# A change to a kernel

A Trainium2 kernel in raw Bass. Each change is traced through the code before it is run; then its result is given, and at the end why.

## The inputs

From the reference program:

~~~python
kernel_name = 'mk_flamingo_gated_d1_seqx_r4_48e99e'
~~~

The reference program's inputs, by name, type and shape:

~~~text
x: float32 [4, 1024, 256]
ctx_1024: float32 [4, 77, 256]
_lenS2: int32 [4]
g_xattn: float32 [1]
g_ffn: float32 [1]
L0_xattn_W: float32 [256, 256]
L0_xattn_b: float32 [256]
L0_ffn_router_w: float32 [8, 256]
L0_ffn_w_gate: float32 [8, 512, 256]
L0_ffn_w_up: float32 [8, 512, 256]
L0_ffn_w_down: float32 [8, 256, 512]
~~~

## The kernel

This version passes the check below.

~~~python
import concourse.bass as bass
from concourse import mybir
from contextlib import ExitStack
F32 = mybir.dt.float32
F32R = mybir.dt.float32r
BF16 = mybir.dt.bfloat16
I32 = mybir.dt.int32
U32 = mybir.dt.uint32
ALU = mybir.AluOpType
ACT = mybir.ActivationFunctionType
AX = mybir.AxisListType
P = 128
BATCH, SEQ, D = 4, 1024, 256
CTX = 77
NE, HID, TOPK = 8, 512, 2
N = BATCH * SEQ
DC, HC = D // P, HID // P
G = 4
GROUPS = N // (G * P)
HALF = GROUPS // 2
NT = N // P
QT = SEQ // P
KR = 96
OW = D + NE
EPS = 1e-5
MASKED = -float(2 ** 100)
REGION = N + P
TILES = (TOPK * N - NE) // P + NE
SPARE = TILES - TOPK * N // P
ROW = D + 1 + NE
TOK, CW = D, D + 1
XR = 8
TURNS = (TILES - 2) // XR
DOWN = 2 * HID
HALVES, HW = DC, DOWN + HC // DC * D
CUTS = 4
PIECE = HALVES * HW // CUTS
EARLY = 6
def moe_flamingo(nc, x, xT, ctx_rows, ctxT, lens, g_x, g_f, w_rows, wT, b_row, b_col, router, weights, out):
    sorted_rows = nc.dram_tensor("sorted_rows", (NE * REGION + SPARE * P, ROW), F32, kind="Internal").ap()
    es = ExitStack()
    with es:
        def sb(name, shape, dt=F32, stack=es):
            return stack.enter_context(nc.sbuf_tensor(name, shape, dt))
        def pb(name, shape, stack):
            return stack.enter_context(nc.psum_tensor(name, shape, F32))
        def sem(name):
            return es.enter_context(nc.semaphore(name))
        ident = sb("ident", [P, P])
        gates = sb("gates", [P, 2])
        tile_expert = sb("tile_expert", [1, TILES], I32)
        tile_row = sb("tile_row", [1, TILES], I32)
        pad_row = sb("pad_row", [1, NE], I32)
        skewed = sb("skewed", [1, 1], I32)
        pad_tile = sb("pad_tile", [P, ROW])
        lo = ExitStack()
        raw = [sb(f"raw{h}", [P, NE, HW], F32, lo) for h in range(HALVES)]
        lo.close()
        w_low = [sb(f"w_low{h}", [P, NE * HW], F32R) for h in range(HALVES)]
        w_high0 = sb("w_high0", [P, NE * HW], F32R)
        a = ExitStack()
        xg = sb("xg", [P, 4 * G, D], F32, a)
        xTg = sb("xTg", [P, 2, DC, G * P], F32, a)
        pay = sb("pay", [P, 2, G, ROW], F32, a)
        kr = sb("kr", [KR, BATCH, D], F32, a)
        krT = sb("krT", [P, BATCH, DC, KR], F32, a)
        ctxT_sb = sb("ctxT_sb", [P, DC, BATCH * CTX], F32, a)
        w_sb = sb("w_sb", [P, DC, D], F32, a)
        wT_sb = sb("wT_sb", [P, DC, OW], F32, a)
        brow = sb("brow", [1, OW], F32, a)
        bcol = sb("bcol", [P, DC], F32, a)
        ones_row = sb("ones_row", [1, CTX], F32, a)
        vw = sb("vw", [CTX, BATCH, OW], F32, a)
        kst = sb("kst", [KR, BATCH, 6], F32, a)
        kmv = sb("kmv", [KR, BATCH, 2], F32, a)
        lens_i = sb("lens_i", [P, BATCH], I32, a)
        lens_f = sb("lens_f", [P, BATCH], F32, a)
        graw = sb("graw", [P, 2], F32, a)
        kpos = sb("kpos", [P, CTX], F32, a)
        qpos = sb("qpos", [P, QT], F32, a)
        kmask = sb("kmask", [P, BATCH * CTX], F32, a)
        qmask = sb("qmask", [P, NT], F32, a)
        tri = sb("tri", [P, P], BF16, a)
        ones = sb("ones", [P, P], BF16, a)
        iota_e = sb("iota_e", [P, NE], F32, a)
        region = sb("region", [P, NE], F32, a)
        tok = sb("tok", [P, NT], I32, a)
        st1 = sb("st1", [P, G, 6], F32, a)
        mv1 = sb("mv1", [P, G, 2], F32, a)
        sm = sb("sm", [P, 2, G, CTX], F32, a)
        mx = sb("mx", [P, G], F32, a)
        ve = sb("ve", [P, 2, 2 * G], F32, a)
        lnv = sb("lnv", [P, 2 * G], F32, a)
        rt0 = sb("rt0", [P, 2 * G], F32, a)
        rt0sq = sb("rt0sq", [P, 2 * G], F32, a)
        rt0v = sb("rt0v", [P, 2 * G], F32, a)
        rt0c = sb("rt0c", [P, 2 * G], F32, a)
        rt = sb("rt", [P, 2, 2 * G], F32, a)
        nb = sb("nb", [P, 2, G], F32, a)
        sr = sb("sr", [P, 2, G, NE], F32, a)
        ex = sb("ex", [P, 2, G, CTX], F32, a)
        rs = sb("rs", [P, 2, G], F32, a)
        eT = sb("eT", [CTX, G * P], F32, a)
        rg = sb("rg", [P, G], F32, a)
        rgt = sb("rgt", [P, G], F32, a)
        lg0 = sb("lg0", [P, G, NE], F32, a)
        lg1 = sb("lg1", [P, G, NE], F32, a)
        lg = sb("lg", [P, G, NE], F32, a)
        st2 = sb("st2", [P, G, 6], F32, a)
        mv2 = sb("mv2", [P, G, 2], F32, a)
        rstd2 = sb("rstd2", [P, 2, G], F32, a)
        nmr2 = sb("nmr2", [P, 2, G], F32, a)
        m8 = sb("m8", [P, G, NE], F32, a)
        mi = sb("mi", [P, G, NE], U32, a)
        oh = sb("oh", [P, TOPK, G, NE], F32, a)
        picks = sb("picks", [P, G, NE], BF16, a)
        npicks = sb("npicks", [P, NE], F32, a)
        carry = sb("carry", [P, NE], BF16, a)
        dl = sb("dl", [P, G], F32, a)
        ed = sb("ed", [P, G], F32, a)
        ed1 = sb("ed1", [P, G], F32, a)
        rw = sb("rw", [P, G], F32, a)
        wk = sb("wk", [P, TOPK, G], F32, a)
        cw = sb("cw", [P, TOPK, G, NE], F32, a)
        place = sb("place", [P, G, NE], F32, a)
        po = sb("po", [P, TOPK, G, NE], F32, a)
        slot = sb("slot", [P, 2, TOPK, G], I32, a)
        need = sb("need", [1, NE], F32, a)
        start = sb("start", [1, NE], F32, a)
        skew_f = sb("skew_f", [1, 1], F32, a)
        soon = sb("soon", [1, NE], F32, a)
        J = sb("J", [1, TILES], F32, a)
        cnt = sb("cnt", [1, NE], F32, a)
        nti = sb("nti", [1, NE], I32, a)
        nts = sb("nts", [1, NE], I32, a)
        ntf = sb("ntf", [1, NE], F32, a)
        cum = sb("cum", [1, NE], F32, a)
        one8 = sb("one8", [1, NE], F32, a)
        past = sb("past", [1, TILES, NE], F32, a)
        pastn = sb("pastn", [1, TILES, NE], F32, a)
        tex = sb("tex", [1, TILES], F32, a)
        before = sb("before", [1, TILES], F32, a)
        rel = sb("rel", [1, TILES], F32, a)
        rel128 = sb("rel128", [1, TILES], F32, a)
        S = pb("S", [P, 2, 512], a)
        ET = pb("ET", [P, 512], a)
        R = pb("R", [P, 512], a)
        O = pb("O", [P, G, 512], a)
        a.close()
        w_high = [w_high0, sb("w_high1", [P, NE * HW], F32R)]
        xt = sb("xt", [P, XR, ROW])
        xtT = sb("xtT", [P, 2, 2, D], F32R)
        hid = sb("hid", [P, HID])
        hT = sb("hT", [P, 2, HID], F32R)
        y = sb("y", [P, 2, D])
        XT = pb("XT", [P, 2, 512], es)
        GT = pb("GT", [P, 512], es)
        UP = pb("UP", [P, 512], es)
        HT = pb("HT", [P, 512], es)
        Y = pb("Y", [P, 2, 512], es)
        kr_zeroed = sem("kr_zeroed")
        small_loaded = sem("small_loaded")
        pool_consts = sem("pool_consts")
        pads_ready = sem("pads_ready")
        setup_steps = sem("setup_steps")
        keys_centred = sem("keys_centred")
        krT_ready = sem("krT_ready")
        krT_copied = sem("krT_copied")
        wr_ready = sem("wr_ready")
        wr_copied = sem("wr_copied")
        vw_ready = sem("vw_ready")
        vw_copied = sem("vw_copied")
        gates_ready = sem("gates_ready")
        raw_loaded = sem("raw_loaded")
        raw_late = sem("raw_late")
        dve_steps = sem("dve_steps")
        var_ready = sem("var_ready")
        ln_ready = sem("ln_ready")
        rsqrt_ready = sem("rsqrt_ready")
        scores_ready = sem("scores_ready")
        scores_free = sem("scores_free")
        negmax_ready = sem("negmax_ready")
        exp_ready = sem("exp_ready")
        expT_ready = sem("expT_ready")
        expT_copied = sem("expT_copied")
        attn_ready = sem("attn_ready")
        attn_used = sem("attn_used")
        bias2_ready = sem("bias2_ready")
        rows_normed = sem("rows_normed")
        gap_ready = sem("gap_ready")
        gap_exp_ready = sem("gap_exp_ready")
        picks_ready = sem("picks_ready")
        ranks_ready = sem("ranks_ready")
        slots_ready = sem("slots_ready")
        counts_ready = sem("counts_ready")
        table_steps = sem("table_steps")
        tables_ready = sem("tables_ready")
        pads_written = sem("pads_written")
        tileT_ready = sem("tileT_ready")
        tile_high = sem("tile_high")
        tile_low = sem("tile_low")
        gate_ready = sem("gate_ready")
        silu_ready = sem("silu_ready")
        up_ready = sem("up_ready")
        hidden_ready = sem("hidden_ready")
        hiddenT_ready = sem("hiddenT_ready")
        hidden_high = sem("hidden_high")
        hidden_low = sem("hidden_low")
        down_ready = sem("down_ready")
        y_ready = sem("y_ready")
        y_added = sem("y_added")
        weight_high = sem("weight_high")
        weight_low = sem("weight_low")
        passed_sp = sem("passed_sp")
        passed_pool = sem("passed_pool")
        passed_dve = sem("passed_dve")
        x_loaded = [sem(f"x_loaded{i}") for i in range(2)]
        xT_loaded = [sem(f"xT_loaded{i}") for i in range(2)]
        x2_stored = [sem(f"x2_stored{i}") for i in range(2)]
        scattered = [sem(f"scattered{i}") for i in range(2)]
        tile_loaded = [sem(f"tile_loaded{i}") for i in range(XR)]
        SCATTERED0 = 16 * TOPK * G
        X2_STORED0 = 16
        NORMED0 = 2
        Y_READY0 = 2
        Y_ADDED0 = 16 * 2
        SMALL = 16 * (BATCH + 9)
        STEPS = 26
        def turns(eng, turn):
            with eng.Fori(0, HALF - 1) as i:
                turn(2 * i, 0, i, 2)
                turn(2 * i + 1, 1, i, 2)
            turn(GROUPS - 2, 0, HALF - 1, 1)
            turn(GROUPS - 1, 1, HALF - 1, 0)
        def slot_of(r, i):
            return (i % 2) * (2 * G) + r * G
        block = es.enter_context(nc.Block())
        @block.sync
        def _(sp):
            x_v = x.rearrange("(n p) d -> p n d", p=P)
            out_v = out[0:N, :].rearrange("(n p) d -> p n d", p=P)
            xT_v = xT.rearrange("(c p) n -> p c n", p=P)
            def load_x(g, r, i):
                sp.dma_start(xg[:, bass.ds(slot_of(r, i), G)], x_v[:, bass.ds(g * G, G), :]).then_inc(x_loaded[r], 16)
            def load_xT(g, r):
                sp.dma_start(xTg[:, r], xT_v[:, :, bass.ds(g * (G * P), G * P)]).then_inc(xT_loaded[r], 16)
            def load_weights(e, done):
                for h in range(HALVES):
                    sp.dma_start(raw[h][:, bass.ds(e, 1), :].rearrange("p e n -> p (e n)"),
                                 weights[bass.ds(e, 1), :, h].rearrange("e p n -> p (e n)")).then_inc(done, 16)
            def small(dst, src):
                sp.dma_start(dst, src).then_inc(small_loaded, 16)
            sp.sem_inc(x2_stored[0], X2_STORED0)
            sp.sem_inc(x2_stored[1], X2_STORED0)
            sp.sem_inc(rows_normed, NORMED0)
            sp.wait_ge(kr_zeroed, 1)
            small(kr[0:CTX, :, :], ctx_rows.rearrange("b k d -> k b d"))
            for b in range(BATCH):
                small(kr[CTX:CTX + NE, b, :], router)
            small(graw[:, 0:1], g_x.to_broadcast([P, 1]))
            small(graw[:, 1:2], g_f.to_broadcast([P, 1]))
            small(lens_i[:], lens.to_broadcast([P, BATCH]))
            small(w_sb[:], w_rows.rearrange("(c p) d -> p c d", p=P))
            small(bcol[:], b_col)
            small(ctxT_sb[:], ctxT.rearrange("(c p) k -> p c k", p=P))
            small(wT_sb[:, :, 0:D], wT.rearrange("(c p) d -> p c d", p=P))
            small(brow[0:1, 0:D], b_row)
            for g in range(2):
                load_x(g, g, 0)
                load_xT(g, g)
            def turn(k, r, i, behind):
                if behind > 1:
                    sp.wait_ge(var_ready, k + 1)
                    sp.wait_ge(x2_stored[r], 16 * i + X2_STORED0)
                    sp.wait_ge(rows_normed, k - 1 + NORMED0)
                    load_x(k + 2, r, i + 1)
                    sp.wait_ge(scores_ready, k + 1)
                    sp.sem_inc(passed_sp)
                    load_xT(k + 2, r)
                sp.wait_ge(attn_used, k + 1)
                sp.sem_inc(passed_sp)
                sp.dma_start(out_v[:, bass.ds(k * G, G), :], xg[:, bass.ds(slot_of(r, i), G)]).then_inc(x2_stored[r], 16)
                if behind > 1:
                    load_weights(k, raw_loaded)
            turns(sp, turn)
            for e in range(EARLY, NE):
                load_weights(e, raw_late)
            sp.wait_ge(tables_ready, 1)
            for e in range(NE):
                at = sp.value_load(pad_row[0:1, e:e + 1], min_val=0, max_val=NE * REGION - P)
                sp.dma_start(sorted_rows[bass.ds(at, P), :], pad_tile[:]).then_inc(pads_written, 16)
            sp.wait_ge(pads_written, 16 * NE)
            for r in range(2):
                sp.wait_ge(scattered[r], SCATTERED0 + 16 * TOPK * G * HALF)
                sp.wait_ge(x2_stored[r], 16 * HALF + X2_STORED0)
            sp.wait_ge(y_added, Y_ADDED0)
            def load_tile(j, s):
                at = sp.value_load(tile_row[0:1, bass.ds(j, 1)], min_val=0,
                                   max_val=NE * REGION + (SPARE - 1) * P)
                sp.dma_start(xt[:, s], sorted_rows[bass.ds(at, P), :]).then_inc(tile_loaded[s], 16)
            for s in range(XR):
                load_tile(s, s)
            with sp.Fori(1, TILES // XR) as i:
                for s in range(XR):
                    sp.wait_ge(y_added, 16 * (XR * i + s - XR + 1) + Y_ADDED0)
                    load_tile(XR * i + s, s)
            for j in range(TILES // XR * XR, TILES):
                sp.wait_ge(y_added, 16 * (j - XR + 1) + Y_ADDED0)
                load_tile(j, j % XR)
            sp.wait_ge(y_added, 16 * TILES + Y_ADDED0)
        @block.gpsimd
        def _(pool):
            nc.gpsimd.memset(ident[:], 1.0)
            nc.gpsimd.memset(tri[:], 1.0)
            nc.gpsimd.memset(ones[:], 1.0)
            nc.gpsimd.memset(pad_tile[:], 0.0)
            nc.gpsimd.memset(one8[:], 1.0).then_inc(pool_consts, 1)
            pool.wait_ge(pool_consts, 1)
            nc.gpsimd.affine_select(out=ident[:], in_=ident[:], pattern=[[-1, P]], compare_op=ALU.is_equal,
                                    fill=0.0, base=0, channel_multiplier=1)
            nc.gpsimd.affine_select(out=tri[:], in_=tri[:], pattern=[[1, P]], compare_op=ALU.is_gt,
                                    fill=0.0, base=0, channel_multiplier=-1)
            for ramp, step, count, by_partition in ((kpos, 1, CTX, 0), (qpos, P, QT, 1), (iota_e, 1, NE, 0),
                                                    (region, REGION, NE, 0), (J, 1, TILES, 0), (tok, P, NT, 1),
                                                    (need, CUTS, NE, 0)):
                nc.gpsimd.iota(ramp[:], [[step, count]], base=2 if ramp is need else 0,
                               channel_multiplier=by_partition,
                               allow_small_or_imprecise_dtypes=True).then_inc(pool_consts, 1)
            nc.gpsimd.iota(pad_tile[:, TOK:TOK + 1].bitcast(I32), [[1, 1]], base=N,
                           channel_multiplier=1).then_inc(pads_ready, 1)
            pool.wait_ge(pads_ready, 1)
            spare = sorted_rows[NE * REGION:, :].rearrange("(k p) c -> p k c", p=P)
            for r, tiles in enumerate(((0, SPARE // 2), (SPARE // 2, SPARE))):
                count = tiles[1] - tiles[0]
                nc.gpsimd.dma_start(spare[:, tiles[0]:tiles[1], :],
                                    pad_tile[:].unsqueeze(1).to_broadcast([P, count, ROW])
                                    ).then_inc(scattered[r], SCATTERED0)
            nc.gpsimd.dma_start(out[N:N + P, :], pad_tile[:, 0:D]).then_inc(y_added, Y_ADDED0)
            def turn(k, r, i, behind):
                pool.wait_ge(rows_normed, k + 1 + NORMED0)
                pool.wait_ge(slots_ready, k + 1)
                pool.sem_inc(passed_pool)
                for t in range(G):
                    for e in range(TOPK):
                        nc.gpsimd.indirect_dma_start(
                            out=sorted_rows,
                            out_offset=bass.IndirectOffsetOnAxis(ap=slot[:, r, e, t:t + 1], axis=0),
                            in_=pay[:, r, t, :], in_offset=None).then_inc(scattered[r], 16)
            turns(pool, turn)
            def add(j, s):
                pool.wait_ge(y_ready, j + 1 + Y_READY0)
                pool.wait_ge(y_added, 16 * j + Y_ADDED0)
                pool.sem_inc(passed_pool)
                nc.gpsimd.indirect_dma_start(
                    out=out, out_offset=bass.IndirectOffsetOnAxis(ap=xt[:, s, TOK:TOK + 1].bitcast(I32), axis=0),
                    in_=y[:, s % 2, :], in_offset=None, compute_op=ALU.add).then_inc(y_added, 16)
            with pool.Fori(0, TILES // XR) as i:
                for s in range(XR):
                    add(XR * i + s, s)
            for j in range(TILES // XR * XR, TILES):
                add(j, j % XR)
        @block.scalar
        def _(act):
            act.sem_inc(y_ready, Y_READY0)
            act.wait_ge(small_loaded, SMALL)
            nc.scalar.activation(gates[:], graw[:], ACT.Tanh).then_inc(gates_ready, 1)
            nc.scalar.preload_act_table_set("natural_log_exp_and_others")
            for b in range(BATCH):
                act.wait_ge(krT_ready, b + 1)
                nc.scalar.copy(krT[:, b], O[:, b, 0:DC * KR].rearrange("p (c k) -> p c k", c=DC)).then_inc(krT_copied, 1)
            act.wait_ge(wr_ready, 1)
            nc.scalar.copy(brow[0:1, D:OW], R[0:1, 0:NE])
            nc.scalar.copy(wT_sb[:, :, D:OW], ET[:, 0:DC * NE].rearrange("p (c k) -> p c k", c=DC)).then_inc(wr_copied, 1)
            for b in range(BATCH):
                act.wait_ge(vw_ready, b + 1)
                nc.scalar.copy(vw[:, b], O[0:CTX, b, 0:OW]).then_inc(vw_copied, 1)
            def inverse_sqrt(k, r):
                act.wait_ge(var_ready, k + 3)
                nc.scalar.activation(lnv[:], ve[:, r], ACT.Ln).then_inc(ln_ready, 1)
                act.wait_ge(ln_ready, k + 3)
                nc.scalar.activation(rt0[:], lnv[:], ACT.Exp, scale=-0.5).then_inc(rsqrt_ready, 1)
            def exponentials(g, r):
                act.wait_ge(negmax_ready, g + 1)
                for t in range(G):
                    last = nc.scalar.activation(ex[:, r, t], sm[:, r, t], ACT.Exp, bias=nb[:, r, t:t + 1],
                                                scale=rt[:, r, t:t + 1], accum_out=rs[:, r, t:t + 1])
                last.then_inc(exp_ready, 1)
            def copy_expT(g):
                act.wait_ge(expT_ready, g + 1)
                nc.scalar.copy(eT[:], ET[0:CTX, :]).then_inc(expT_copied, 1)
            for g in range(2):
                inverse_sqrt(g - 2, g)
                exponentials(g, g)
                copy_expT(g)
            def turn(k, r, i, behind):
                def norm(t):
                    rows = xg[:, bass.ds(slot_of(r, i) + t, 1), :].rearrange("p t d -> p (t d)")
                    return nc.scalar.activation(pay[:, r, t, 0:D], rows, ACT.Identity,
                                                bias=nmr2[:, r, t:t + 1], scale=rstd2[:, r, t:t + 1])
                inverse_sqrt(k, r)
                if behind > 1:
                    exponentials(k + 2, r)
                act.wait_ge(gap_ready, k + 1)
                nc.scalar.activation(ed[:], dl[:], ACT.Exp).then_inc(gap_exp_ready, 1)
                act.wait_ge(bias2_ready, k + 1)
                act.wait_ge(scattered[r], 16 * TOPK * G * i + SCATTERED0)
                norm(0)
                norm(1)
                if behind > 1:
                    copy_expT(k + 2)
                norm(2)
                norm(3)
                nc.scalar.copy(pay[:, r, :, TOK].bitcast(I32), tok[:, bass.ds(k * G, G)]).then_inc(rows_normed, 1)
            turns(act, turn)
            def cut_high(e, h, at, size):
                return nc.scalar.copy(w_high[h][:, bass.ds(e * HW + at, size)],
                                      raw[h][:, bass.ds(e, 1), at:at + size].rearrange("p e n -> p (e n)"))
            def cut_all_high(e):
                for h in range(HALVES):
                    last = cut_high(e, h, 0, HW)
                last.then_inc(weight_high, 1)
            act.wait_ge(raw_loaded, 16 * HALVES * EARLY)
            cut_all_high(0)
            def tile_highs(j, s):
                act.wait_ge(tileT_ready, j + 1)
                nc.scalar.copy(xtT[:, s % 2, 0], XT[:, s % 2, 0:D]).then_inc(tile_high, 1)
            def silu(j, s):
                act.wait_ge(gate_ready, j + 1)
                nc.scalar.activation(hid[:], GT[:], ACT.Silu).then_inc(silu_ready, 1)
            def hidden_highs(j):
                act.wait_ge(hiddenT_ready, j + 1)
                nc.scalar.copy(hT[:, 0], HT[:]).then_inc(hidden_high, 1)
            def weigh(j, s, e):
                act.wait_ge(down_ready, j + 1)
                act.wait_ge(y_added, 16 * (j - 1) + Y_ADDED0)
                nc.scalar.mul(y[:, s % 2], Y[:, s % 2, 0:D], xt[:, s, bass.ds(e + CW, 1)]).then_inc(y_ready, 1)
            act.wait_ge(tables_ready, 1)
            is_skewed = act.value_load(skewed[:], min_val=0, max_val=1)
            with act.If(is_skewed == 1):
                act.wait_ge(raw_late, 16 * HALVES * (NE - EARLY))
                for e in range(1, NE):
                    cut_all_high(e)
            tile_highs(0, 0)
            tile_highs(1, 1)
            silu(0, 0)
            def turn(j, s, after=2, piece_of=None):
                hidden_highs(j)
                e = act.value_load(tile_expert[0:1, bass.ds(j, 1)], min_val=0, max_val=NE - 1)
                if after > 0:
                    silu(j + 1, s + 1)
                if after > 1:
                    tile_highs(j + 2, s + 2)
                if piece_of is not None:
                    with act.If(is_skewed == 0):
                        at = s % CUTS * PIECE
                        cut_high(piece_of, at // HW, at % HW, PIECE).then_inc(weight_high, 1)
                weigh(j, s, e)
            act.wait_ge(raw_late, 16 * HALVES * (NE - EARLY))
            with act.Fori(0, NE // 2 - 1) as i:
                for s in range(XR):
                    turn(XR * i + s, s, piece_of=2 * i + 1 + s // CUTS)
            for s in range(XR):
                turn(XR * (NE // 2 - 1) + s, s, piece_of=NE - 1 if s < CUTS else None)
            with act.Fori(NE // 2, TURNS) as i:
                for s in range(XR):
                    turn(XR * i + s, s)
            for j in range(TURNS * XR, TILES):
                turn(j, j % XR, TILES - 1 - j)
        @block.vector
        def _(dve):
            tt, ts, stt = nc.vector.tensor_tensor, nc.vector.tensor_scalar, nc.vector.scalar_tensor_tensor
            def per_expert(v):
                return v.unsqueeze(2).to_broadcast([P, G, NE])
            def per_tile(v):
                return v.unsqueeze(1).to_broadcast([P, G, NE])
            nc.vector.memset(kr[:], 0.0).then_inc(kr_zeroed, 1)
            nc.vector.memset(carry[:], 0.0)
            nc.vector.memset(ve[:], 1.0)
            nc.vector.memset(ones_row[:], 1.0).then_inc(setup_steps, 1)
            dve.wait_ge(setup_steps, 1)
            dve.wait_ge(small_loaded, SMALL)
            for b in range(BATCH):
                last = nc.vector.bn_stats(kst[:, b], kr[:, b])
            last.then_inc(setup_steps, 1)
            dve.wait_ge(setup_steps, 2)
            for b in range(BATCH):
                last = nc.vector.bn_aggr(kmv[:, b], kst[:, b])
            last.then_inc(setup_steps, 1)
            dve.wait_ge(setup_steps, 3)
            for b in range(BATCH):
                ts(kr[:, b], kr[:, b], kmv[:, b, 0:1], None, ALU.subtract).then_inc(keys_centred, 1)
            nc.vector.tensor_copy(lens_f[:], lens_i[:]).then_inc(setup_steps, 1)
            dve.wait_ge(setup_steps, 4)
            dve.wait_ge(pool_consts, 8)
            for b in range(BATCH):
                ts(kmask[:, b * CTX:(b + 1) * CTX], kpos[:], lens_f[:, b:b + 1], MASKED, ALU.is_ge, ALU.mult)
                last = ts(qmask[:, b * QT:(b + 1) * QT], qpos[:], lens_f[:, b:b + 1], None, ALU.is_ge)
            last.then_inc(setup_steps, 1)
            dve.wait_ge(setup_steps, 5)
            dve.wait_ge(gates_ready, 1)
            base = [0, 0]
            def mark(ins):
                base[1] += 1
                ins.then_inc(dve_steps, 1)
                return base[1]
            def after(step):
                dve.wait_ge(dve_steps, base[0] + step)
            def rows(r, i, t):
                return xg[:, bass.ds(slot_of(r, i) + t, 1), :].rearrange("p t d -> p (t d)")
            def statistics(st, r, i):
                for t in range(G):
                    last = nc.vector.bn_stats(st[:, t], rows(r, i, t))
                return last
            def aggregates(mv, st):
                dve.sem_inc(passed_dve)
                for t in range(G):
                    last = nc.vector.bn_aggr(mv[:, t], st[:, t])
                return last
            def variances(out_, mv):
                return ts(out_, mv[:, :, 1], EPS, float(D), ALU.add, ALU.mult)
            def masked_scores(g, q, b):
                dve.wait_ge(scores_ready, g + 1)
                for t in range(G):
                    last = stt(out=sm[:, q, t], in0=kmask[:, bass.ds(b * CTX, CTX)],
                               scalar=qmask[:, bass.ds(g * G + t, 1)],
                               in1=S[:, q, t * KR:t * KR + CTX], op0=ALU.mult, op1=ALU.add)
                return last
            def router_part(q):
                nc.vector.tensor_copy(
                    sr[:, q], S[:, q, 0:G * KR].rearrange("p (t k) -> p t k", t=G)[:, :, CTX:CTX + NE]
                ).then_inc(scores_free, 1)
            def refine(k, r):
                dve.wait_ge(rsqrt_ready, k + 3)
                after(mark(tt(out=rt0sq[:], in0=rt0[:], in1=rt0[:], op=ALU.mult)))
                after(mark(tt(out=rt0v[:], in0=rt0sq[:], in1=ve[:, r], op=ALU.mult)))
                after(mark(ts(rt0c[:], rt0v[:], -0.5, 1.5, ALU.mult, ALU.add)))
                return mark(tt(out=rt[:, r], in0=rt0c[:], in1=rt0[:], op=ALU.mult))
            def negated_maxima(q):
                stt(out=nb[:, q], in0=mx[:], scalar=-1.0, in1=rt[:, q, 0:G],
                    op0=ALU.mult, op1=ALU.mult).then_inc(negmax_ready, 1)
            for g in range(2):
                dve.wait_ge(x_loaded[g], 16)
                after(mark(statistics(st1, g, 0)))
                after(mark(aggregates(mv1, st1)))
                variances(ve[:, g, 0:G], mv1).then_inc(var_ready, 1)
                scores0 = mark(masked_scores(g, g, 0))
                router_part(g)
                after(scores0)
                nc.vector.tensor_reduce(mx[:], sm[:, g], axis=AX.X, op=ALU.max)
                after(refine(g - 2, g))
                negated_maxima(g)
            first = base[1]
            def turn(k, r, i, behind):
                base[0] = base[0] + base[1] if behind == 0 else k * STEPS + first
                base[1] = 0
                dve.wait_ge(exp_ready, k + 1)
                inv = mark(nc.vector.reciprocal(rg[:], rs[:, r]))
                if behind > 1:
                    dve.wait_ge(x_loaded[r], 16 * (i + 1) + 16)
                    dve.sem_inc(passed_dve)
                    stats1 = mark(statistics(st1, r, i + 1))
                after(inv)
                factor = mark(ts(rgt[:], rg[:], gates[:, 0:1], None, ALU.mult))
                if behind > 1:
                    after(stats1)
                    moments1 = mark(aggregates(mv1, st1))
                after(factor)
                dve.wait_ge(attn_ready, k + 1)
                tt(out=lg0[:], in0=O[:, :, D:OW], in1=per_expert(rgt[:]), op=ALU.mult)
                for t in range(G):
                    last = stt(out=rows(r, i, t), in0=O[:, t, 0:D], scalar=rgt[:, t:t + 1], in1=rows(r, i, t),
                               op0=ALU.mult, op1=ALU.add)
                last.then_inc(attn_used, 1)
                if behind > 1:
                    after(moments1)
                    variances(ve[:, r, 0:G], mv1)
                dve.wait_ge(attn_used, k + 1)
                dve.sem_inc(passed_dve)
                stats2 = mark(statistics(st2, r, i))
                sums = mark(tt(out=lg1[:], in0=lg0[:], in1=sr[:, r], op=ALU.add))
                after(stats2)
                moments2 = mark(aggregates(mv2, st2))
                after(moments2)
                variances(ve[:, r, G:2 * G], mv2).then_inc(var_ready, 1)
                if behind > 1:
                    scores = mark(masked_scores(k + 2, r, i + 1))
                    router_part(r)
                    after(scores)
                    nc.vector.tensor_reduce(mx[:], sm[:, r], axis=AX.X, op=ALU.max)
                after(refine(k, r))
                if behind > 1:
                    negated_maxima(r)
                root = mark(ts(rstd2[:, r], rt[:, r, G:2 * G], float(D) ** 0.5, None, ALU.mult))
                after(root)
                logits = mark(tt(out=lg[:], in0=lg1[:], in1=per_expert(rstd2[:, r]), op=ALU.mult))
                stt(out=nmr2[:, r], in0=mv2[:, :, 0], scalar=-1.0, in1=rstd2[:, r],
                    op0=ALU.mult, op1=ALU.mult).then_inc(bias2_ready, 1)
                after(logits)
                dve.sem_inc(passed_dve)
                for t in range(G):
                    last = nc.vector.max(m8[:, t], lg[:, t])
                largest = mark(last)
                after(largest)
                tt(out=dl[:], in0=m8[:, :, 1], in1=m8[:, :, 0], op=ALU.subtract).then_inc(gap_ready, 1)
                for t in range(G):
                    last = nc.vector.max_index(mi[:, t], m8[:, t], lg[:, t])
                after(mark(last))
                for e in range(TOPK):
                    last = tt(out=oh[:, e], in0=per_tile(iota_e[:]), in1=per_expert(mi[:, :, e]), op=ALU.is_equal)
                after(mark(last))
                tt(out=picks[:], in0=oh[:, 0], in1=oh[:, 1], op=ALU.add).then_inc(picks_ready, 1)
                dve.wait_ge(gap_exp_ready, k + 1)
                above = mark(ts(ed1[:], ed[:], 1.0, None, ALU.add))
                dve.wait_ge(ranks_ready, k + 1)
                places = mark(tt(out=place[:], in0=R[:, 0:G * NE].rearrange("p (t e) -> p t e", t=G),
                                 in1=per_tile(region[:]), op=ALU.add))
                after(above)
                share = mark(nc.vector.reciprocal(rw[:], ed1[:]))
                after(places)
                for e in range(TOPK):
                    last = tt(out=po[:, e], in0=oh[:, e], in1=place[:], op=ALU.mult)
                own = mark(last)
                after(share)
                first_w = mark(ts(wk[:, 0], rw[:], gates[:, 1:2], None, ALU.mult))
                after(own)
                dve.wait_ge(scattered[r], 16 * TOPK * G * i + SCATTERED0)
                with nc.allow_low_precision(reason="whole numbers below 2**24, summed in float32"):
                    nc.vector.tensor_reduce(slot[:, r], po[:], axis=AX.X, op=ALU.add)
                after(first_w)
                second_w = mark(tt(out=wk[:, 1], in0=wk[:, 0], in1=ed[:], op=ALU.mult))
                dve.wait_ge(picks_ready, k + 1)
                counted = mark(nc.vector.tensor_reduce(npicks[:], picks[:].rearrange("p t e -> p e t"),
                                                       axis=AX.X, op=ALU.add))
                after(second_w)
                for e in range(TOPK):
                    last = tt(out=cw[:, e], in0=oh[:, e], in1=per_expert(wk[:, e]), op=ALU.mult)
                weighed = mark(last)
                after(counted)
                carried = mark(tt(out=carry[:], in0=carry[:], in1=npicks[:], op=ALU.add))
                after(weighed)
                tt(out=pay[:, r, :, CW:ROW], in0=cw[:, 0], in1=cw[:, 1], op=ALU.add).then_inc(slots_ready, 1)
                assert behind < 2 or base[1] == STEPS, base[1]
            turns(dve, turn)
            done = [0]
            def step(ins):
                done[0] += 1
                ins.then_inc(table_steps, 1)
                dve.wait_ge(table_steps, done[0])
            dve.wait_ge(counts_ready, 1)
            nc.vector.tensor_copy(cnt[:], R[0:1, 0:NE])
            step(ts(nti[:], R[0:1, 0:NE], float(P - 1), None, ALU.add))
            tt(out=pad_row[:], in0=region[0:1, :], in1=cnt[:], op=ALU.add)
            step(nc.vector.tensor_single_scalar(nts[:], nti[:], P.bit_length() - 1, ALU.logical_shift_right))
            step(nc.vector.tensor_copy(ntf[:], nts[:]))
            step(nc.vector.tensor_tensor_scan(cum[:], one8[:], ntf[:], 0.0, ALU.mult, ALU.add))
            tt(out=start[:], in0=cum[:], in1=ntf[:], op=ALU.subtract)
            step(tt(out=past[:], in0=J[:].unsqueeze(2).to_broadcast([1, TILES, NE]),
                    in1=cum[:].unsqueeze(1).to_broadcast([1, TILES, NE]), op=ALU.is_ge))
            tt(out=soon[:], in0=start[:], in1=need[:], op=ALU.is_lt)
            nc.vector.tensor_reduce(tex[:], past[:], axis=AX.X, op=ALU.add)
            step(tt(out=pastn[:], in0=past[:], in1=ntf[:].unsqueeze(1).to_broadcast([1, TILES, NE]), op=ALU.mult))
            nc.vector.tensor_reduce(skew_f[:], soon[0:1, 1:NE], axis=AX.X, op=ALU.max)
            step(nc.vector.tensor_reduce(before[:], pastn[:], axis=AX.X, op=ALU.add))
            nc.vector.tensor_copy(skewed[:], skew_f[:])
            step(tt(out=rel[:], in0=J[:], in1=before[:], op=ALU.subtract))
            step(ts(rel128[:], rel[:], float(P), None, ALU.mult))
            ts(tile_expert[:], tex[:], float(NE - 1), None, ALU.min)
            stt(out=tile_row[:], in0=tex[:], scalar=float(REGION), in1=rel128[:],
                op0=ALU.mult, op1=ALU.add).then_inc(tables_ready, 1)
            def cut_low(e, h, at, size):
                return tt(out=w_low[h][:, bass.ds(e * HW + at, size)],
                          in0=raw[h][:, bass.ds(e, 1), at:at + size].rearrange("p e n -> p (e n)"),
                          in1=w_high[h][:, bass.ds(e * HW + at, size)].bitcast(F32), op=ALU.subtract)
            def cut_all_low(e):
                dve.wait_ge(weight_high, e + 1)
                for h in range(HALVES):
                    last = cut_low(e, h, 0, HW)
                last.then_inc(weight_low, 1)
            cut_all_low(0)
            def tile_lows(j, s):
                dve.wait_ge(tile_high, j + 1)
                tt(out=xtT[:, s % 2, 1], in0=XT[:, s % 2, 0:D], in1=xtT[:, s % 2, 0].bitcast(F32),
                   op=ALU.subtract).then_inc(tile_low, 1)
            def gate_up(j, s):
                dve.wait_ge(up_ready, j + 1)
                tt(out=hid[:], in0=hid[:], in1=UP[:], op=ALU.mult).then_inc(hidden_ready, 1)
            def hidden_lows(j):
                dve.wait_ge(hidden_high, j + 1)
                tt(out=hT[:, 1], in0=HT[:], in1=hT[:, 0].bitcast(F32), op=ALU.subtract).then_inc(hidden_low, 1)
            is_skewed = dve.value_load(skewed[:], min_val=0, max_val=1)
            with dve.If(is_skewed == 1):
                for e in range(1, NE):
                    cut_all_low(e)
            tile_lows(0, 0)
            tile_lows(1, 1)
            dve.wait_ge(silu_ready, 1)
            gate_up(0, 0)
            def turn(j, s, after=2, piece_of=None):
                hidden_lows(j)
                if after > 1:
                    tile_lows(j + 2, s + 2)
                if after == 1:
                    dve.wait_ge(silu_ready, j + 2)
                if after > 0:
                    gate_up(j + 1, s + 1)
                if piece_of is not None:
                    with dve.If(is_skewed == 0):
                        dve.wait_ge(weight_high, j + 2)
                        at = s % CUTS * PIECE
                        last = cut_low(piece_of, at // HW, at % HW, PIECE)
                        if s % CUTS == CUTS - 1:
                            last.then_inc(weight_low, 1)
            with dve.Fori(0, NE // 2 - 1) as i:
                for s in range(XR):
                    turn(XR * i + s, s, piece_of=2 * i + 1 + s // CUTS)
            for s in range(XR):
                turn(XR * (NE // 2 - 1) + s, s, piece_of=NE - 1 if s < CUTS else None)
            with dve.Fori(NE // 2, TURNS) as i:
                for s in range(XR):
                    turn(XR * i + s, s)
            for j in range(TURNS * XR, TILES):
                turn(j, j % XR, TILES - 1 - j)
        @block.tensor
        def _(pe):
            mm = nc.tensor.matmul
            pe.wait_ge(pool_consts, 2)
            for b in range(BATCH):
                pe.wait_ge(keys_centred, b + 1)
                for c in range(DC):
                    last = nc.tensor.transpose(O[:, b, c * KR:(c + 1) * KR], kr[:, b, c * P:(c + 1) * P],
                                               ident[0:KR, 0:KR])
                last.then_inc(krT_ready, 1)
            pe.wait_ge(krT_copied, BATCH)
            def scores(g, r, b):
                for t in range(G):
                    for c in range(DC):
                        last = mm(S[:, r, t * KR:(t + 1) * KR], xTg[:, r, c, t * P:(t + 1) * P],
                                  krT[:, bass.ds(b, 1), c, :].rearrange("p b k -> p (b k)"),
                                  start=(c == 0), stop=(c == DC - 1))
                last.then_inc(scores_ready, 1)
            pe.wait_ge(small_loaded, SMALL)
            routerT = krT[:, 0, :, CTX:CTX + NE]
            for dc in range(DC):
                for c in range(DC):
                    mm(ET[:, dc * NE:(dc + 1) * NE], w_sb[:, c, dc * P:(dc + 1) * P], routerT[:, c],
                       start=(c == 0), stop=(c == DC - 1))
            for c in range(DC):
                last = mm(R[0:1, 0:NE], bcol[:, c:c + 1], routerT[:, c], start=(c == 0), stop=(c == DC - 1))
            last.then_inc(wr_ready, 1)
            for g in range(2):
                pe.wait_ge(xT_loaded[g], 16)
                scores(g, g, 0)
            pe.wait_ge(wr_copied, 1)
            for b in range(BATCH):
                for c in range(DC):
                    mm(O[0:CTX, b, 0:OW], ctxT_sb[:, c, b * CTX:(b + 1) * CTX], wT_sb[:, c], start=(c == 0), stop=False)
                mm(O[0:CTX, b, 0:OW], ones_row[:], brow[:], start=False, stop=True).then_inc(vw_ready, 1)
            pe.wait_ge(vw_copied, BATCH)
            def transpose_exp(g, r):
                pe.wait_ge(exp_ready, g + 1)
                for t in range(G):
                    last = nc.tensor.transpose(ET[0:CTX, t * P:(t + 1) * P], ex[:, r, t], ident[:])
                last.then_inc(expT_ready, 1)
            def attention(g, b):
                pe.wait_ge(expT_copied, g + 1)
                for t in range(G):
                    last = mm(O[:, t, 0:OW], eT[:, t * P:(t + 1) * P],
                              vw[:, bass.ds(b, 1), :].rearrange("p b k -> p (b k)"), start=True, stop=True)
                last.then_inc(attn_ready, 1)
            transpose_exp(0, 0)
            attention(0, 0)
            transpose_exp(1, 1)
            def turn(k, r, i, behind):
                if behind > 1:
                    pe.wait_ge(xT_loaded[r], 16 * i + 32)
                    pe.wait_ge(scores_free, k + 1)
                    scores(k + 2, r, i + 1)
                if behind > 0:
                    pe.wait_ge(attn_used, k + 1)
                    attention(k + 1, i + r)
                pe.wait_ge(picks_ready, k + 1)
                ranks = R[:, 0:G * NE].rearrange("p (t e) -> p t e", t=G)
                mm(ranks, ones[:], carry[:].unsqueeze(1).to_broadcast([P, G, NE]), start=True, stop=False)
                for t in range(G - 1):
                    mm(ranks[:, t + 1:G], ones[:], picks[:, t:t + 1].to_broadcast([P, G - 1 - t, NE]),
                       start=False, stop=False, skip_group_check=True)
                mm(ranks, tri[:], picks[:], start=False, stop=True).then_inc(ranks_ready, 1)
                if behind > 1:
                    transpose_exp(k + 2, r)
            turns(pe, turn)
            pe.wait_ge(slots_ready, GROUPS)
            mm(R[:, 0:NE], ones[:], carry[:], start=True, stop=True).then_inc(counts_ready, 1)
            def expert(j):
                return pe.value_load(tile_expert[0:1, bass.ds(j, 1)], min_val=0, max_val=NE - 1)
            def transpose_tile(s):
                for c in range(DC):
                    last = nc.tensor.transpose(XT[:, s % 2, c * P:(c + 1) * P], xt[:, s % XR, c * P:(c + 1) * P], ident[:])
                last.then_inc(tileT_ready, 1)
            parts = (w_high, w_low)
            HI_LO = ((0, 0), (0, 1), (1, 0))
            def first_layer(bank, s, e, k):
                for c in range(DC):
                    for n, (px, pw) in enumerate(HI_LO):
                        last = mm(bank[:], xtT[:, s % 2, px, c * P:(c + 1) * P],
                                  parts[pw][c][:, bass.ds(e * HW + k * HID, HID)],
                                  start=(c == 0 and n == 0), stop=(c == DC - 1 and n == 2))
                return last
            def gate(j, s, e):
                pe.wait_ge(tile_low, j + 1)
                first_layer(GT, s, e, 0).then_inc(gate_ready, 1)
            def up(j, s, e):
                first_layer(UP, s, e, 1).then_inc(up_ready, 1)
            def transpose_hidden(j, s):
                pe.wait_ge(hidden_ready, j + 1)
                for c in range(HC):
                    last = nc.tensor.transpose(HT[:, c * P:(c + 1) * P], hid[:, c * P:(c + 1) * P], ident[:])
                last.then_inc(hiddenT_ready, 1)
            def down(j, s, e):
                pe.wait_ge(hidden_low, j + 1)
                for px in range(2):
                    for c in range(HC):
                        for pw in range(2 - px):
                            last = mm(Y[:, s % 2, 0:D], hT[:, px, c * P:(c + 1) * P],
                                      parts[pw][c // (HC // DC)][:, bass.ds(e * HW + DOWN + c % (HC // DC) * D, D)],
                                      start=(px == 0 and c == 0 and pw == 0), stop=(px == 1 and c == HC - 1))
                last.then_inc(down_ready, 1)
            def turn(j, s, turns, e=None, e1=None, after=2):
                e2 = None
                transpose_hidden(j, s)
                if after > 0:
                    if e1 is None:
                        e1 = expert(j + 1)
                    gate(j + 1, s + 1, e1)
                if after > 1:
                    pe.wait_ge(tile_loaded[(s + 2) % XR], 16 * (turns + 1 + (s + 2) // XR))
                    transpose_tile(s + 2)
                if after > 0:
                    up(j + 1, s + 1, e1)
                if after > 1:
                    e2 = expert(j + 2)
                if e is None:
                    e = expert(j)
                down(j, s, e)
                return e1, e2
            pe.wait_ge(tables_ready, 1)
            e = expert(0)
            for j in range(2):
                pe.wait_ge(tile_loaded[j], 16)
                transpose_tile(j)
            gate(0, 0, e)
            up(0, 0, e)
            with pe.Fori(0, TURNS) as i:
                e, e1 = None, None
                for s in range(XR):
                    e, e1 = turn(XR * i + s, s, i, e, e1)
            e, e1 = None, None
            for j in range(TURNS * XR, TILES):
                e, e1 = turn(j, j % XR, TURNS, e, e1, TILES - 1 - j)
def kernel(x, ctx_1024, _lenS2, g_xattn, g_ffn, L0_xattn_W, L0_xattn_b, L0_ffn_router_w, L0_ffn_w_gate,
           L0_ffn_w_up, L0_ffn_w_down):
    import numpy as np
    import concourse.bacc as bacc
    from concourse.bass_utils import run_bass_kernel_spmd
    rows = np.asarray(x).reshape(N, D)
    ctx = np.asarray(ctx_1024)
    W = np.asarray(L0_xattn_W)
    b = np.asarray(L0_xattn_b)
    def by_chunk(w):
        e, rows_, cols = w.shape
        return w.reshape(e, rows_ // P, P, cols).transpose(0, 2, 1, 3)
    gate, up, down = (by_chunk(np.asarray(w).transpose(0, 2, 1)) for w in (L0_ffn_w_gate, L0_ffn_w_up, L0_ffn_w_down))
    weights = np.concatenate([np.stack([gate, up], axis=3).reshape(NE, P, HALVES, DOWN),
                              down.reshape(NE, P, HALVES, HW - DOWN)], axis=3)
    laid_out = {
        "x": rows, "xT": rows.T,
        "ctx_rows": ctx, "ctxT": ctx.reshape(BATCH * CTX, D).T,
        "lens": np.asarray(_lenS2).reshape(1, BATCH),
        "g_x": np.asarray(g_xattn).reshape(1, 1), "g_f": np.asarray(g_ffn).reshape(1, 1),
        "w_rows": W, "wT": W.T, "b_row": b.reshape(1, D), "b_col": b.reshape(DC, P).T,
        "router": np.asarray(L0_ffn_router_w), "weights": weights,
    }
    nc = bacc.Bacc("TRN2", target_bir_lowering=False, num_devices=1, dynamic_dma_scratch_size=4096)
    arrays, args = {}, []
    for name, a in laid_out.items():
        a = np.ascontiguousarray(a)
        arrays[f"in_{name}"] = a
        args.append(nc.dram_tensor(f"in_{name}", a.shape, mybir.dt.from_np(a.dtype), kind="ExternalInput").ap())
    args.append(nc.dram_tensor("out_rows", (N + P, D), F32, kind="ExternalOutput").ap())
    moe_flamingo(nc, *args)
    r = run_bass_kernel_spmd(nc, [arrays], core_ids=[0])
    return r.results[0]["out_rows"][:N].reshape(BATCH, SEQ, D)
~~~

## The check

Each version is built for the chip and then run in the instruction-level simulator with its race detector on. The run must end, and the outputs must be finite and agree with the reference within bounds. A version can fail by a data race, a semaphore race, a deadlock, NaN or inf, wrong values, a read of memory that it has not written, or a refusal by the build. The simulator fills memory that was never written with NaN and refuses most reads of bytes that still belong to an earlier tile. The race detector takes semaphore waits and drains, with what follows from them, as order. Queue order serves between TensorE's matmuls and transposes, except in the row-tile case below; on another engine it does not order a compute instruction's write after an earlier compute instruction's read, whatever the distance. It also counts as data races, when nothing orders them, two engines on one PSUM bank and 32-partition quadrant, reads included; two matmuls from different row tiles of one tiling mode into one bank and quadrant; and two Pool instructions in which different Q7 cores both read or both write the same 16 partitions, the cores being counted from each operand's start partition. A wait on an engine's compute instruction covers its earlier compute instructions. Most reads of SBUF or PSUM bytes last written under another tensor's name are refused, padding included.

## Change 1, to the kernel above

~~~diff
--- before.py
+++ after.py
@@ -277,11 +277,10 @@
                     sp.wait_ge(scores_ready, k + 1)
                     sp.sem_inc(passed_sp)
                     load_xT(k + 2, r)
+                    load_weights(k, raw_loaded)
                 sp.wait_ge(attn_used, k + 1)
                 sp.sem_inc(passed_sp)
                 sp.dma_start(out_v[:, bass.ds(k * G, G), :], xg[:, bass.ds(slot_of(r, i), G)]).then_inc(x2_stored[r], 16)
-                if behind > 1:
-                    load_weights(k, raw_loaded)
             turns(sp, turn)
             for e in range(EARLY, NE):
                 load_weights(e, raw_late)
~~~

### Trace

1. The diff has one hunk, inside the SP `turn`. It removes `if behind > 1: load_weights(k, raw_loaded)` from after the store of `out_v`. It puts the call at the end of the earlier `if behind > 1:` block, after `load_xT(k + 2, r)` and before `sp.wait_ge(attn_used, k + 1)`. It touches `raw[0]` and `raw[1]`, the DRAM tensor `weights`, the semaphore `raw_loaded`, and the issue order on the SP queue. No shape, threshold or allocation changes.

2. Trip counts. GROUPS = 4096 / 512 = 8 and HALF = 4. `with eng.Fori(0, HALF - 1) as i` gives i = 0, 1, 2, so k = 0..5 with behind = 2. Then k = 6 has behind 1 and k = 7 has behind 0. The guard is `behind > 1` in both versions, so experts 0..5 are loaded in the turns, once each, and `for e in range(EARLY, NE)` loads 6 and 7. Every expert is still covered.

3. Does any other tensor live where the moved DMA writes? HW = 1024 + 2 * 256 = 1536, so each `raw[h]` takes 8 * 1536 * 4 = 49152 bytes per partition. `lo.close()` frees both, and `w_low` takes two tensors of the same size, so `w_low[h]` lies on `raw[h]`. `w_high0` is allocated next, and the whole stack `a` comes after it. `xg`, `xTg`, `pay` and every other phase-one buffer therefore lie outside `raw`. Issuing the load before `attn_used` reaches k + 1 cannot overwrite attention data.

4. Who else touches the `raw` bytes? The ScalarE reads come from `cut_high`, first after `act.wait_ge(raw_loaded, 16 * HALVES * EARLY)`, that is 192. Six experts times two halves times 16 is 192, so the wait passes only when all twelve DMAs have completed. This matters because the Trainium skill's page on DMA says two DMAs in flight on one semaphore can mix their partial increments. Here only the full sum is awaited, so no mixture can satisfy it early. The wait sits after `turns(act, turn)` and is unchanged.

5. The VectorE accesses are `cut_low`, which reads `raw` and writes `w_low` in place. `cut_all_low(0)` waits on `weight_high` for 1, which follows the ScalarE wait on 192. Experts 6 and 7 come after `raw_late` reaches 16 * 2 * 2 = 64 on ScalarE, and VectorE again follows through `weight_high`. No `w_low` write can precede an early load, because expert slices differ and the first cut needs all 192. This suspicion closes on the `raw_loaded` wait.

6. Could the loads write one another's bytes? For k = 0 the slices are `raw[0][:, 0]` and `raw[1][:, 0]`, for k = 3 they are slice 3, and for k = 5 slice 5. All are disjoint, so no order between them is needed. The source `weights` is an input that nothing writes.

7. Did anything lean on the removed position for order? The next turn's `load_x(k + 2, r, i + 1)` is preceded by waits on `var_ready`, `x2_stored[r]` and `rows_normed`, none of which is `raw_loaded`. The slot it fills at k = 0, r = 0 is (1 % 2) * 8 = 8, while the store of turn 0 reads slot 0. At k = 2, i = 1 it refills slot 0, with `x2_stored[0]` awaited at 16 + 16 = 32, which covers the store of turn 0. That protection is a semaphore and does not depend on the weight loads.

8. Is the store still ordered after the attention update? `sp.wait_ge(attn_used, k + 1)` and `sp.sem_inc(passed_sp)` still stand directly before it. Likewise `scores_ready` at k + 1 and the same increment still stand before `load_xT(k + 2, r)`, which refills `xTg[:, r]`. The loads come after `load_xT`, so they do not part that wait from its user. `passed_sp` receives the same increments in the same order.

9. Can the new order deadlock? `load_weights` has no wait of its own and needs only the DMA engines. At k = 0, SP issues two loads and then waits for `attn_used` at 1, which DVE raises from `exp_ready`, `attn_ready` and `x_loaded[0]` at 32. The last comes from `load_x(2, 0, 1)`, issued earlier in the turn. PE's scores for group 2 need `xT_loaded[0]` at 32, from `load_xT`, also issued already. Nothing waited on sits behind the loads in a cycle; k = 5 behaves alike, and k = 6 and 7 skip the block.

10. Legality: the expression `bass.ds(e, 1)` with e = k is the same operand inside the same Fori, on the same HWDGE queue. Each load has 128 partitions of contiguous 6144-byte rows, far below the limit of 65,535 descriptors per engine.

11. Weighing. The riskiest new access is the earlier write of `raw[h]` while phase one runs. It closes on the allocation order, with `raw` under `w_low` and apart from stack `a`, and on the unchanged `act.wait_ge(raw_loaded, 16 * HALVES * EARLY)`. The remaining effect is timing of DMA traffic. The forecast is that the version passes.

Verdict before the run: it passes the check (chance of passing: 97 in 100).

### Result

The version failed with a data race.

~~~text
RaceCondition: Single-core race (core 0)
WRITE(w_high1) without proper synchronization with prior op READ(xg) that updates x2_stored1 to 64, but this WRITE only waited on x2_stored1 >= 48. The prior op is SDMA packets on HWDGE queue of SP (qSPDynamicHW) engines 0,1,2,3,4,5,6,7,8,9,10,11,12,13,14,15 (#46 on engine 0).
Prior Instruction I-215 :  SP DMACopy out=[dt.float32@out_rows_set:R[SP_tmp_205][[256, 128], [32768, 4], [1, 256]], R64[SP_bcreg1_lo:SP_bcreg1_hi]] in=[dt.float32@xg_set:R[SP_tmp_213][[4096, 128], [256, 4], [1, 256]], R64[SP_bcreg1_lo:SP_bcreg1_hi]] queue=qSPDynamicHW mode=Copy oob_is_err=True cce_op=AluOpType.bypass single_packet=False ant_dge_precooked=True  update:S[x2_stored1]+=16
Current Instruction I-1298 : ACT TensorCopy out=[dt.float32r@w_high1_set:[[12288, 128], [1, 1536]]] in=[dt.float32@raw1_set:[[12288, 128], [1, 1536]]]  update:S[weight_high]++1
~~~

## Trying a fix

The message sets ACT's cut of `raw1` into `w_high1` against the `out_v` store that raises `x2_stored1` to 64. From 16, the third odd store, k = 5, gives 64; it reads `xg` slots 4 to 7. `w_high1` is allocated after `a.close()`, on `xg`; expert 0 fills 6144 bytes, slots 0 to 5. Before the change `load_weights(5, raw_loaded)` followed that store on the same rings, where a later write comes after an earlier read, so the wait for 192 covered it. Moving the call ahead of the store lost that; the known 48 covers only k = 3. ACT must wait for the store. A wait for 64 would race with store 7's unordered increment; 80 counts all four. Store 4 still precedes load 5, and stores 6 and 7 precede the `raw_late` loads.

~~~diff
--- before.py
+++ after.py
@@ -420,4 +420,5 @@
                 last.then_inc(weight_high, 1)
             act.wait_ge(raw_loaded, 16 * HALVES * EARLY)
+            act.wait_ge(x2_stored[1], 16 * HALF + X2_STORED0)
             cut_all_high(0)
             def tile_highs(j, s):
~~~

The new wait reaches 16 * 4 + 16 = 80 only when every odd store has completed, so store 5's read precedes the first write of `w_high1`. No uncounted increment remains. SP issues store 7 after `attn_used` reaches 8, which needs only ACT work from turns before this wait, so no cycle arises. Store 4 leans on ring order before load 5, as store 5 did in the passing kernel. No allocation changes, and the moved loads stay early. Chance of passing: 92 in 100.

The patched version passed the check.

The pass confirms that order after the k = 5 store was missing. The patch cures the fault and keeps every moved load early; the patched version was not run on a chip. ScalarE's first cut now also awaits store 7. "the known 48 covers only k = 3" is false: it covers k = 1 too. Unmended: in the skewed branch, experts 4 and 5 overwrite `pay` without awaiting the last scatters.

## Why change 1 failed

The deciding rule is that a later packet's write on one ring comes after an earlier packet's read. The Trainium skill's DMA page gives the same guarantee: when a later descriptor completes, the earlier ones have finished reading. Both DMAs span 128 partitions and use all 16 engines, so the old order protected the cut.

On a chip nothing holds the write back either, so a late store could send wrong rows to `out`. The intervening work makes the window small; not run.

The trace in hindsight. Step 3 placed stack `a` after `w_high0` and cleared the DMA's destination, but never asked what is allocated over `a`. Steps 4 and 5 then treated the wait on `raw_loaded` as guarding `raw` alone, although `cut_high` also writes `w_high[h]`.

Step 7 asked whether anything leaned on the old position, but tested only refills of `xg` by `load_x`, which `x2_stored` guards. Turns 6 and 7 load nothing, so the next writer of slots 4 and 5 is `cut_all_high(0)`. Step 11 wrongly took the unchanged wait as closing the risk: its threshold stayed the same, but what its completion implied had changed. Computing `slot_of(1, 2)` = 4 and the 6144-byte slice would have shown the collision. The counts of twelve loads and 192 were right.

To carry over. When a DMA is moved ahead of another on one queue, list every instruction, on any engine, that is ordered after the overtaken DMA only through a wait on the moved DMA's semaphore, and check all it writes, including tensors allocated over freed buffers, against what the overtaken DMA still reads.
